# First raw-Bass version of a fused dense graph-attention layer with residual layernorm: resident adjacency, three-engine pipeline over 64 chunks, PE transposes and per-row statistics

A Trainium2 kernel in raw Bass, reviewed for correctness before it was run.

## The reference

~~~python
import numpy as np
import jax
import jax.numpy as jnp
def _softmax(x, axis=-1):
    return jax.nn.softmax(x, axis=axis)
def _gelu(x):
    return jax.nn.gelu(x, approximate=True)
def _silu(x):
    return jax.nn.silu(x)
def _sigmoid(x):
    return jax.nn.sigmoid(x)
def _layernorm(x, axis=-1, eps=1e-05):
    m = jnp.mean(x, axis=axis, keepdims=True)
    v = jnp.var(x, axis=axis, keepdims=True)
    return (x - m) / jnp.sqrt(v + eps)
def _scatter_add(tgt, idx, src, axis=0):
    return tgt.at[idx].add(src)
def _segment_sum(src, seg, n):
    return jax.ops.segment_sum(src, seg, n)
kernel_name = 'mk_adj_resnorm_d1_adj_r2_5f6a17'
def setup_inputs(seed: int=0):
    np.random.seed(seed)
    _w = jnp.asarray
    def _rec_inputs():
        import jax
        import jax.numpy as jnp
        _gk = jax.random.key(seed)
        x = -9.806e-05 + 1 * jax.random.normal(jax.random.fold_in(_gk, 1), (2048, 128), jnp.float32)
        _a = jax.random.bernoulli(jax.random.fold_in(_gk, 2), 0.00195312, (2048, 2048))
        _a = jnp.logical_or(_a, jnp.swapaxes(_a, -1, -2))
        _a = jnp.logical_or(_a, jnp.eye(2048, dtype=bool))
        _af = _a.astype(jnp.float32)
        _af = _af * jax.random.uniform(jax.random.fold_in(_gk, 3), (2048, 2048), jnp.float32, 0.05, 1)
        adj = _af
        return (x, adj)
    x, adj = _rec_inputs()
    def _L0_gnn_setup():
        import jax, jax.numpy as jnp
        import numpy as np
        N_NODE = 2048
        N_FEA_IN = 128
        N_FEA_OUT = 128
        key = jax.random.key(seed)
        k_x, k_a, k_w, k_att = jax.random.split(key, 4)
        stdv_w = 1.0 / np.sqrt(N_FEA_OUT)
        stdv_a = 1.0 / np.sqrt(2 * N_FEA_OUT)
        X = jax.random.normal(k_x, (N_NODE, N_FEA_IN), dtype=jnp.float32)
        A = jax.random.uniform(k_a, (N_NODE, N_NODE), dtype=jnp.float32)
        W = jax.random.uniform(k_w, (N_FEA_IN, N_FEA_OUT), minval=-stdv_w, maxval=stdv_w, dtype=jnp.float32)
        a = jax.random.uniform(k_att, (1, 2 * N_FEA_OUT), minval=-stdv_a, maxval=stdv_a, dtype=jnp.float32)
        return {'X': X, 'A': A, 'W': W, 'a': a}
    _L0_gnn_all = _L0_gnn_setup()
    _L0_gnn_in = {k: v for k, v in _L0_gnn_all.items() if k in ('W', 'a')}
    del _L0_gnn_all
    return {'x': x, 'adj': adj, 'L0_gnn_W': _L0_gnn_in['W'], 'L0_gnn_a': _L0_gnn_in['a']}
def reference(x, adj, L0_gnn_W, L0_gnn_a):
    import jax
    import jax.numpy as jnp
    def _L0_gnn_ref(X, A, W, a):
        import jax, jax.numpy as jnp
        import numpy as np
        N_NODE = 2048
        N_FEA_IN = 128
        N_FEA_OUT = 128
        XW = jnp.matmul(X, W)
        f = W.shape[1]
        s_col = jnp.matmul(XW, a[0, :f])
        s_row = jnp.matmul(XW, a[0, f:])
        Z1 = jax.nn.leaky_relu(s_row[:, None] + s_col[None, :], negative_slope=0.01)
        den = jnp.exp(Z1)
        num = jnp.matmul(A, den)
        att = jnp.where(num != 0, den / jnp.where(num != 0, num, 1.0), 0.0)
        H = jnp.matmul(A, jnp.matmul(att, XW))
        return H
    x = _layernorm(x + _L0_gnn_ref(x, adj, L0_gnn_W, L0_gnn_a), axis=-1)
    return x
_drawn_inputs = setup_inputs
def setup_inputs(seed=0):
    import zlib
    import numpy as np
    out = dict(_drawn_inputs(seed))
    spreads = {}
    factors = {}
    for name, (base, spread) in spreads.items():
        noise = np.random.default_rng([zlib.crc32(name.encode()), seed]).standard_normal(out[name].shape)
        drawn = base * np.exp(spread * noise) if base else spread * noise
        out[name] = jnp.asarray(drawn.astype(out[name].dtype))
    for name, factor in factors.items():
        out[name] = (out[name] * factor).astype(out[name].dtype)
    return out
~~~

## The kernel

A first version; none has passed the check yet.

The kernel keeps the transposed adjacency in SBUF and walks the 16 column blocks of the attention matrix in four 512-wide chunks. For each block it builds `den` from broadcast row and column scores, multiplies by the adjacency into PSUM banks 0-3, normalises on VectorE and accumulates `att @ XW` into banks 4-7. TensorE runs one chunk ahead, `den`, `att`, `dn` and `xwp` are double-buffered, and the middle block pairs run in per-engine `Fori` loops whose wait values come from the block index. A tail transposes B, multiplies by the adjacency again, transposes H, adds `x` and applies layernorm.

~~~python
import concourse.bass as bass
from concourse import mybir
from contextlib import ExitStack
P = 128
W = 512
FEAT = 128
def graph_attention_layernorm(nc, xT, x, adjT, w, a2, out):
    F32 = mybir.dt.float32
    ALU = mybir.AluOpType
    ACT = mybir.ActivationFunctionType
    N = x.shape[0]
    NB = N // P
    NC = N // W
    NP2 = NB // 2
    SLOPE = 0.01
    EPS = 1e-5
    ctx = ExitStack()
    with ctx:
        def sb(name, shape):
            return ctx.enter_context(nc.sbuf_tensor(name, shape, F32))
        def sem(name):
            return ctx.enter_context(nc.semaphore(name))
        AT = sb("AT", [P, NB, N])
        den0 = sb("den0", [P, NB, P])
        den1 = sb("den1", [P, NB, P])
        den = [den0, den1]
        rrow = sb("rrow", [P, N])
        crow = sb("crow", [P, N])
        xw = sb("xw", [P, NB, FEAT])
        xTs = sb("xTs", [P, N])
        att = sb("att", [P, 2, W])
        zt = sb("zt", [P, W])
        dn = sb("dn", [P, 2, W])
        safe = sb("safe", [P, W])
        xwp = sb("xwp", [P, 2, FEAT])
        ws = sb("ws", [P, FEAT])
        a2s = sb("a2s", [P, 2])
        acs = sb("acs", [P, 2, P])
        ones = sb("ones", [P, P])
        ident = sb("ident", [P, P])
        rc = sb("rc", [P, NB, 2])
        epst = sb("epst", [P, 1])
        stats = sb("stats", [P, NB, 6])
        mv = sb("mv", [P, NB, 2])
        rstd = sb("rstd", [P, NB])
        xwT = den1[:, :, :].rearrange("p b j -> p (b j)")
        BT = xTs
        B = den0
        HT = crow
        xs = den1
        y = xw
        ps = ctx.enter_context(nc.psum_tensor("ps", [P, 8, W], F32))
        num = [ps[:, c, :] for c in range(NC)]
        bt = [ps[:, NC + c, :] for c in range(NC)]
        s_in = sem("inputs_loaded")
        s_at = sem("adj_loaded")
        s_x = sem("x_loaded")
        s_pool = sem("constants_set")
        s_acs = sem("a_spread")
        s_p0 = sem("setup_products")
        s_e0 = sem("setup_evicted")
        s_lz = sem("den_exponent_ready")
        s_xwp = sem("xwp_ready")
        s_den = sem("den_ready")
        s_num = sem("num_ready")
        s_dz = sem("att_exponent_ready")
        s_dn = sem("att_den_ready")
        s_att = sem("att_ready")
        s_bt = sem("bt_added")
        s_v = sem("vector_steps")
        s_bts = sem("bt_evicted")
        s_tb = sem("b_transposed")
        s_bs = sem("b_evicted")
        s_ht = sem("ht_ready")
        s_hts = sem("ht_evicted")
        s_th = sem("h_transposed")
        s_var = sem("variances_ready")
        s_std = sem("std_ready")
        s_y = sem("y_ready")
        s_out = sem("stored")
        block = ctx.enter_context(nc.Block())
        PER_CHUNK = 5
        PER_BLOCK = NC * PER_CHUNK + 1
        def before(J, c):
            return J * PER_BLOCK + 1 + c * PER_CHUNK + (c > 0)
        def masked(J, c):
            return before(J, c) + PER_CHUNK
        @block.sync
        def _(sp):
            sp.dma_start(xTs[:, :], xT).then_inc(s_in, 16)
            sp.dma_start(ws[:, :], w).then_inc(s_in, 16)
            sp.dma_start(a2s[:, :], a2).then_inc(s_in, 16)
            for b in range(NB):
                sp.dma_start(AT[:, b, :], adjT[b * P:(b + 1) * P, :]).then_inc(s_at, 16)
            sp.wait_ge(s_num, NB * NC)
            sp.dma_start(xs[:, :, :], x.rearrange("(b p) f -> p b f", p=P)).then_inc(s_x, 16)
            for h in range(2):
                sp.wait_ge(s_y, h + 1)
                sp.dma_start(out.rearrange("(b p) f -> p b f", p=P)[:, h * 8:(h + 1) * 8, :],
                             y[:, h * 8:(h + 1) * 8, :]).then_inc(s_out, 16)
            sp.wait_ge(s_out, 32)
        @block.gpsimd
        def _(pool):
            nc.gpsimd.memset(ones[:, :], 1.0).then_inc(s_pool, 1)
            nc.gpsimd.memset(epst[:, :], EPS).then_inc(s_pool, 1)
            pool.wait_ge(s_pool, 2)
            nc.gpsimd.affine_select(out=ident[:, :], in_=ones[:, :], compare_op=ALU.is_equal, fill=0.0, base=0,
                                    pattern=[[-1, P]], channel_multiplier=1).then_inc(s_pool, 1)
        @block.tensor
        def _(pe):
            pe.wait_ge(s_in, 48)
            for c in range(NC):
                mm = nc.tensor.matmul(num[c], ws[:, :], xTs[:, c * W:(c + 1) * W], start=True, stop=True)
            mm.then_inc(s_p0, 1)
            for b in range(NB):
                mm = nc.tensor.matmul(bt[b // 4][:, (b % 4) * P:(b % 4 + 1) * P], xTs[:, b * P:(b + 1) * P], ws[:, :],
                                      start=True, stop=True)
            mm.then_inc(s_p0, 1)
            pe.wait_ge(s_e0, 1)
            pe.wait_ge(s_acs, 2)
            for c in range(NC):
                mm = nc.tensor.matmul(num[c], acs[:, 1, :], xwT[:, c * W:(c + 1) * W], start=True, stop=True)
            mm.then_inc(s_p0, 1)
            pe.wait_ge(s_e0, 2)
            for c in range(NC):
                mm = nc.tensor.matmul(bt[c], acs[:, 0, :], xwT[:, c * W:(c + 1) * W], start=True, stop=True)
            mm.then_inc(s_p0, 1)
            pe.wait_ge(s_e0, 3)
            for b in range(NB):
                mm = nc.tensor.matmul(num[0][:, 2 * b:2 * b + 2], xwT[:, b * P:(b + 1) * P], a2s[:, :],
                                      start=True, stop=True)
            mm.then_inc(s_p0, 1)
            pe.wait_ge(s_e0, 5)
            pe.wait_ge(s_at, 16 * NB)
            def add_bt(J, pu, c, t, first, last):
                if c == 0:
                    pe.wait_ge(s_xwp, J + 1)
                pe.wait_ge(s_att, t + 1)
                nc.tensor.matmul(bt[c], xwp[:, pu, :], att[:, c % 2, :],
                                 start=first, stop=last).then_inc(s_bt, 1)
            def pair(J0, first):
                for u in range(2):
                    pe.wait_ge(s_den, J0 + u + 1)
                    for c in range(NC):
                        t = (J0 + u) * NC + c
                        if not (first and u == 0):
                            pe.wait_ge(s_v, masked(J0 + u - 1, c))
                        for k in range(NB):
                            mm = nc.tensor.matmul(num[c], den[u][:, k, :], AT[:, k, c * W:(c + 1) * W],
                                                  start=(k == 0), stop=(k == NB - 1))
                        mm.then_inc(s_num, 1)
                        if not (first and u == 0 and c == 0):
                            pu, pc = (u, c - 1) if c else (u - 1, NC - 1)
                            add_bt(J0 + pu, pu % 2, pc, t - 1, first and pu == 0, False)
            pair(0, True)
            with pe.Fori(1, NP2) as p:
                pair(2 * p, False)
            add_bt(NB - 1, 1, NC - 1, NB * NC - 1, False, True)
            pe.wait_ge(s_pool, 3)
            pe.wait_ge(s_bts, 1)
            for b in range(NB):
                mm = nc.tensor.transpose(num[b // 4][:, (b % 4) * P:(b % 4 + 1) * P], BT[:, b * P:(b + 1) * P], ident[:, :])
            mm.then_inc(s_tb, 1)
            pe.wait_ge(s_bs, 1)
            for c in range(NC):
                for k in range(NB):
                    mm = nc.tensor.matmul(bt[c], B[:, k, :], AT[:, k, c * W:(c + 1) * W], start=(k == 0), stop=(k == NB - 1))
                mm.then_inc(s_ht, 1)
            for c in range(NC):
                pe.wait_ge(s_hts, c + 1)
                for b in range(4 * c, 4 * c + 4):
                    mm = nc.tensor.transpose(num[c][:, (b % 4) * P:(b % 4 + 1) * P], HT[:, b * P:(b + 1) * P], ident[:, :])
                mm.then_inc(s_th, 1)
        @block.scalar
        def _(act):
            act.wait_ge(s_p0, 1)
            nc.scalar.activation(xwT[:, :], ps[:, 0:4, :].rearrange("p c w -> p (c w)"), ACT.Identity).then_inc(s_e0, 1)
            act.wait_ge(s_p0, 2)
            act.wait_ge(s_e0, 1)
            nc.scalar.activation(xw[:, :, :].rearrange("p b f -> p (b f)"),
                                 ps[:, 4:8, :].rearrange("p c w -> p (c w)"), ACT.Identity).then_inc(s_e0, 1)
            def exps(J, u, first=False):
                if not first:
                    act.wait_ge(s_bt, (J - 1) * NC)
                nc.scalar.copy(xwp[:, u, :], xw[:, bass.ds(J, 1), :]).then_inc(s_xwp, 1)
                act.wait_ge(s_lz, J + 1)
                nc.scalar.activation(den[u][:, :, :], den[u][:, :, :], ACT.Exp).then_inc(s_den, 1)
            act.wait_ge(s_e0, 2)
            exps(0, 0, True)
            def pair(J0, first, last):
                for u in range(2):
                    for c in range(NC):
                        t = (J0 + u) * NC + c
                        act.wait_ge(s_dz, t + 1)
                        nc.scalar.activation(dn[:, c % 2, :], dn[:, c % 2, :], ACT.Exp).then_inc(s_dn, 1)
                        if c == 0 and not (last and u == 1):
                            exps(J0 + u + 1, 1 - u, first and u == 0)
            pair(0, True, False)
            with act.Fori(1, NP2 - 1) as p:
                pair(2 * p, False, False)
            pair(NB - 2, False, True)
            act.wait_ge(s_bt, NB * NC)
            nc.scalar.activation(BT[:, :], ps[:, 4:8, :].rearrange("p c w -> p (c w)"), ACT.Identity).then_inc(s_bts, 1)
            act.wait_ge(s_tb, 1)
            nc.scalar.activation(B[:, :, :].rearrange("p b f -> p (b f)"),
                                 ps[:, 0:4, :].rearrange("p c w -> p (c w)"), ACT.Identity).then_inc(s_bs, 1)
            for c in range(NC):
                act.wait_ge(s_ht, c + 1)
                nc.scalar.activation(HT[:, c * W:(c + 1) * W], bt[c], ACT.Identity).then_inc(s_hts, 1)
            act.wait_ge(s_var, 1)
            nc.scalar.activation(rstd[:, :], mv[:, :, 1], ACT.Sqrt, bias=epst[:, :]).then_inc(s_std, 1)
        @block.vector
        def _(dve):
            dve.wait_ge(s_pool, 2)
            dve.wait_ge(s_in, 48)
            for h in range(2):
                nc.vector.tensor_scalar(acs[:, h, :], ones[:, :], a2s[:, h:h + 1], None, ALU.mult).then_inc(s_acs, 1)
            dve.wait_ge(s_e0, 2)
            dve.wait_ge(s_p0, 3)
            nc.vector.tensor_copy(rrow[:, :], ps[:, 0:4, :].rearrange("p c w -> p (c w)")).then_inc(s_e0, 1)
            dve.wait_ge(s_p0, 4)
            nc.vector.tensor_copy(crow[:, :], ps[:, 4:8, :].rearrange("p c w -> p (c w)")).then_inc(s_e0, 1)
            dve.wait_ge(s_p0, 5)
            nc.vector.tensor_copy(rc[:, :, :].rearrange("p b t -> p (b t)"), ps[:, 0, 0:2 * NB]).then_inc(s_e0, 1)
            dve.wait_ge(s_e0, 5)
            def exponent(J, u, v):
                flat = den[u][:, :, :].rearrange("p b j -> p (b j)")
                for k in range(NB):
                    i = nc.vector.tensor_scalar(den[u][:, k, :], crow[:, bass.ds(J * P, P)], rc[:, k, 1:2], None, ALU.add)
                i.then_inc(s_v, 1)
                dve.wait_ge(s_v, v + 1)
                nc.vector.scalar_tensor_tensor(flat, flat, SLOPE, flat, ALU.mult, ALU.max).then_inc(s_lz, 1)
            exponent(0, 0, 0)
            def pair(J0, first, last):
                for u in range(2):
                    J = J0 + u
                    for c in range(NC):
                        t = J * NC + c
                        q = c % 2
                        cs = slice(c * W, (c + 1) * W)
                        v = before(J, c)
                        nc.vector.tensor_scalar(zt[:, :], rrow[:, cs], rc[:, bass.ds(J, 1), 0], None, ALU.add).then_inc(s_v, 1)
                        dve.wait_ge(s_v, v + 1)
                        nc.vector.scalar_tensor_tensor(dn[:, q, :], zt[:, :], SLOPE, zt[:, :],
                                                       ALU.mult, ALU.max).then_inc(s_dz, 1)
                        dve.wait_ge(s_num, t + 1)
                        nc.vector.tensor_scalar(zt[:, :], num[c], 0.0, None, ALU.is_equal).then_inc(s_v, 1)
                        dve.wait_ge(s_v, v + 2)
                        nc.vector.tensor_tensor(safe[:, :], zt[:, :], num[c], ALU.add).then_inc(s_v, 1)
                        dve.wait_ge(s_v, v + 3)
                        nc.vector.reciprocal(safe[:, :], safe[:, :]).then_inc(s_v, 1)
                        dve.wait_ge(s_dn, t + 1)
                        nc.vector.scalar_tensor_tensor(dn[:, q, :], num[c], 0.0, dn[:, q, :],
                                                       ALU.not_equal, ALU.mult).then_inc(s_v, 1)
                        dve.wait_ge(s_v, v + 5)
                        if not (first and u == 0 and c < 2):
                            dve.wait_ge(s_bt, t - 1)
                        nc.vector.tensor_tensor(att[:, q, :], dn[:, q, :], safe[:, :], ALU.mult).then_inc(s_att, 1)
                        if c == 0 and not (last and u == 1):
                            exponent(J + 1, 1 - u, v + PER_CHUNK)
            pair(0, True, False)
            with dve.Fori(1, NP2 - 1) as p:
                pair(2 * p, False, False)
            pair(NB - 2, False, True)
            dve.wait_ge(s_x, 16)
            v = 1 + NB * PER_BLOCK - 1
            for c in range(NC):
                dve.wait_ge(s_th, c + 1)
                for b in range(4 * c, 4 * c + 4):
                    nc.vector.tensor_tensor(y[:, b, :], xs[:, b, :], num[c][:, (b % 4) * P:(b % 4 + 1) * P],
                                            ALU.add).then_inc(s_v, 1)
                    v += 1
                    dve.wait_ge(s_v, v)
                    nc.vector.bn_stats(stats[:, b, :], y[:, b, :]).then_inc(s_v, 1)
                    v += 1
                    dve.wait_ge(s_v, v)
                    i = nc.vector.bn_aggr(mv[:, b, :], stats[:, b, :])
            i.then_inc(s_var, 1)
            dve.wait_ge(s_std, 1)
            nc.vector.reciprocal(rstd[:, :], rstd[:, :]).then_inc(s_v, 1)
            dve.wait_ge(s_v, v + 1)
            for b in range(NB):
                i = nc.vector.tensor_scalar(y[:, b, :], y[:, b, :], mv[:, b, 0:1], rstd[:, b:b + 1],
                                            ALU.subtract, ALU.mult)
                if b % 8 == 7:
                    i.then_inc(s_y, 1)
def kernel(x, adj, L0_gnn_W, L0_gnn_a):
    import numpy as np
    import concourse.bacc as bacc
    from concourse import mybir
    from concourse.bass_utils import run_bass_kernel_spmd
    a = np.asarray(L0_gnn_a)
    x = np.asarray(x)
    arrays = {
        "xT": np.ascontiguousarray(x.T),
        "x": np.ascontiguousarray(x),
        "adjT": np.ascontiguousarray(np.asarray(adj).T),
        "w": np.ascontiguousarray(L0_gnn_W),
        "a2": np.ascontiguousarray(a.reshape(2, FEAT).T),
    }
    nc = bacc.Bacc("TRN2", target_bir_lowering=False, num_devices=1)
    args = [nc.dram_tensor(n, v.shape, mybir.dt.from_np(v.dtype), kind="ExternalInput").ap() for n, v in arrays.items()]
    args.append(nc.dram_tensor("out", x.shape, mybir.dt.float32, kind="ExternalOutput").ap())
    graph_attention_layernorm(nc, *args)
    r = run_bass_kernel_spmd(nc, [arrays], core_ids=[0])
    return r.results[0]["out"]
~~~

## The check

The check is the build for the chip, then a run in the instruction-level simulator with its race detector on. The run must end, and the outputs must be finite and agree with the reference within bounds. The ways it can end:

A. it passes
B. a data race: two accesses to the same memory (SBUF, PSUM or DRAM) that nothing orders, a PSUM bank conflict among them
C. a semaphore race: a wait that different increments can meet, or an increment or clear that is not ordered with a wait and can change what the wait sees
D. deadlock or hang: instructions wait on each other for ever, whether the build finds the cycle, the simulator stops, or the run times out
E. NaN or inf turns up in an output or on the way
F. wrong values: finite, but they differ from the reference by more than the check allows
G. a read of memory that was never written or still holds another tile's data, or an access out of bounds
H. the build refuses the kernel: no space, an operand or instruction that the hardware rules do not allow, or a check of the builder such as low-precision accumulation
I. the chip stops the program with an error

## The review, before the run

**Semaphore arithmetic.** `s_v` rises once in `exponent(0)`. Each block then adds 4 chunks × 5 steps plus one for the next exponent, so `PER_BLOCK` = 21. `before(0,1)` = 7 matches 1 + 5 + 1, and `before(1,0)` = 22 matches 1 + 21. Block 15 builds no exponent, so the tail starts at 336, which is `1 + NB * PER_BLOCK - 1`. The tail adds 33, and the last wait is 369. `masked(J,c)` is the count after the third reader of `num[c]`, so `pe.wait_ge(s_v, masked(J0 + u - 1, c))` frees the bank correctly.

**Mixed producers.** Only `s_e0` has two incrementing engines. ACT makes increments 1 and 2, and DVE waits for 2 before adding 3 to 5, so no wait is ambiguous. Shared DMA semaphores are waited on only at full totals (48, 256, 32).

**Deadlock.** PE issues num(t), then bt(t-1). DVE at chunk t needs `s_num` t+1 and `s_bt` t-1. The second is bt(t-2), issued before num(t). ACT performs `Exp(dn)` before `exps(J+1)`. That helper waits for `s_bt` = 4J, met by bt(4J-1) after num(4J), which already has its `den`. Its `s_lz` wait follows DVE's chunk 4J. No cycle. PE runs p = 1..7; ACT and DVE run p = 1..6 plus a peeled pair. All reach 64 chunks.

**Buffers reused in flight.**
- `att[q]`: rewritten after `dve.wait_ge(s_bt, t - 1)`, so bt(t-2) has read it.
- `xwp[u]`: rewritten after `s_bt` ≥ (J-1)·4, which ends block J-2.
- `den[1-u]`: rewritten after `s_num` 4J+1, past all products of block J-1.
- `xwT` on `den1`: last PE read is `s_p0` 5, which DVE awaits.
- `xs` on `den1`: loaded after `s_num` 64.
- `B`, `BT`, `HT`, `y` on `den0`, `xTs`, `crow`, `xw`: earlier users are ordered through `s_bt`, `s_lz` and `s_th`.

**PSUM.** In setup, PE writes one half while ACT or DVE reads the other. In the loop, only PE touches banks 4-7, and DVE reads bank c only between `s_num` and the masked wait. `start=True` reaches each `bt` bank once, at J = 0, so later adds keep their bits. The `rc` and transpose groups sharing a bank are single matmuls. The Trainium skill's PSUM page says `first_mm` clears bits and leaves data.

**Stop flags.** Of the `att @ XW` accumulations, only `bt[3]` gets `stop=True`. `bt[0]` to `bt[2]` are read and restarted without one. The same page reports no observable effect of `last_mm` on hardware, so values are safe. A simulator check on open groups would object.

**Same-engine hazards.** Every DVE read-after-write has a wait. One write-after-read has none: the leaky-relu step reads `zt`, then `nc.vector.tensor_scalar(zt[:, :], num[c], 0.0, None, ALU.is_equal)` overwrites it, with only `s_num` between. VectorE is a strict FIFO (the skill's VectorE and PSUM pages), so this should hold. `safe` and `dn` are covered by later `s_v` waits.

**Space.** SBUF totals about 196,800 bytes per partition, under roughly 208 KiB usable. PSUM uses exactly eight banks.

**Operands.** `nc.scalar.copy(xwp[:, u, :], xw[:, bass.ds(J, 1), :])` pairs [128,128] with [128,1,128]. Element counts agree, but a strict shape check would refuse it. `rc[:, bass.ds(J, 1), 0]` is a pointer scalar at a register offset, another builder-dependent form. No VectorE instruction takes two PSUM inputs. ScalarE's sqrt bias is a tile, and `epst` is ordered through DVE and `s_var`.

**Layout and numerics.** `adjT` rows give num transposed, [j, i]. `rrow` plus `rc[...,0]` gives the matching `den`. `xwp` and `att` give B transposed, and both later transposes restore rows. Zero masking matches the reference. Everything is fp32. No element is read before it is written.

**Least trusted:** the `xwp` copy with its extra unit dimension, then the unclosed `bt` groups and the unguarded `zt` reuse.

A 0.57, B 0.10, C 0.03, D 0.03, E 0.02, F 0.04, G 0.04, H 0.15, I 0.02

Forecast: A.

## The result

The version failed with a data race.

~~~text
RaceCondition: Single-core race (core 0)
WRITE(zt) without proper synchronization with prior op READ(zt) which is DVE instruction #24, but this WRITE is only synchronized with DVE instructions through #23.
Prior Instruction I-772 : DVE TensorScalarPtr wait:S[vector_steps]>=2 out=[dt.float32@dn_set:[[1024, 128], [1, 512]]] in=[dt.float32@zt_set:[[512, 128], [1, 512]], 0.01, dt.float32@zt_set:[[512, 128], [1, 512]]] op0=AluOpType.mult reverse0=False op1=AluOpType.max reverse1=False apply_transpose=False is_tensor_scalar_addr=False is_scalar_tensor_tensor=True is_tensor_tensor_scan=False negate_second_output=False  update:S[att_exponent_ready]++1
Current Instruction I-774 : DVE TensorScalarPtr wait:S[num_ready]>=1 out=[dt.float32@zt_set:[[512, 128], [1, 512]]] in=[dt.float32@ps_set:[[4096, 128], [1, 512]], 0] op0=AluOpType.is_equal reverse0=False op1=AluOpType.bypass reverse1=False apply_transpose=False is_tensor_scalar_addr=False is_scalar_tensor_tensor=False is_tensor_tensor_scan=False negate_second_output=False  update:S[vector_steps]++1
~~~

## The repair

A later version passed the same check. Against the failing version:

~~~diff
--- before.py
+++ after.py
@@ -138,7 +138,7 @@
                 pe.wait_ge(s_att, t + 1)
                 nc.tensor.matmul(bt[c], xwp[:, pu, :], att[:, c % 2, :],
                                  start=first, stop=last).then_inc(s_bt, 1)
-            def pair(J0, first):
+            def pair(J0, first, last):
                 for u in range(2):
                     pe.wait_ge(s_den, J0 + u + 1)
                     for c in range(NC):
@@ -151,10 +151,11 @@
                         mm.then_inc(s_num, 1)
                         if not (first and u == 0 and c == 0):
                             pu, pc = (u, c - 1) if c else (u - 1, NC - 1)
-                            add_bt(J0 + pu, pu % 2, pc, t - 1, first and pu == 0, False)
-            pair(0, True)
-            with pe.Fori(1, NP2) as p:
-                pair(2 * p, False)
+                            add_bt(J0 + pu, pu % 2, pc, t - 1, first and pu == 0, last and pu == 1)
+            pair(0, True, False)
+            with pe.Fori(1, NP2 - 1) as p:
+                pair(2 * p, False, False)
+            pair(NB - 2, False, True)
             add_bt(NB - 1, 1, NC - 1, NB * NC - 1, False, True)
             pe.wait_ge(s_pool, 3)
             pe.wait_ge(s_bts, 1)
@@ -238,11 +239,14 @@
                         t = J * NC + c
                         q = c % 2
                         cs = slice(c * W, (c + 1) * W)
-                        v = before(J, c)
+                        v = before(J, c) - (last and u == 1 and c > 0)
                         nc.vector.tensor_scalar(zt[:, :], rrow[:, cs], rc[:, bass.ds(J, 1), 0], None, ALU.add).then_inc(s_v, 1)
                         dve.wait_ge(s_v, v + 1)
+                        if not (first and u == 0 and c == 0):
+                            dve.wait_ge(s_att, t)
                         nc.vector.scalar_tensor_tensor(dn[:, q, :], zt[:, :], SLOPE, zt[:, :],
                                                        ALU.mult, ALU.max).then_inc(s_dz, 1)
+                        dve.wait_ge(s_dz, t + 1)
                         dve.wait_ge(s_num, t + 1)
                         nc.vector.tensor_scalar(zt[:, :], num[c], 0.0, None, ALU.is_equal).then_inc(s_v, 1)
                         dve.wait_ge(s_v, v + 2)
~~~

## Which parts matter

Each of these was run through the same check:

- the repair without its part at lines 241 to 246 (from `v = before(J, c)`) of the failing version: failed with a data race, as before

## Why

The fault is a write-after-read on `zt` inside one chunk of the VectorE program.

`nc.vector.scalar_tensor_tensor(dn[:, q, :], zt[:, :], SLOPE, zt[:, :],` reads `zt` and signals only `s_dz`. VectorE then waits with `dve.wait_ge(s_num, t + 1)` and overwrites `zt` in `nc.vector.tensor_scalar(zt[:, :], num[c], 0.0, None, ALU.is_equal)`. VectorE never waits on `s_dz`.

The `s_num` wait does not cover the read indirectly. The product `num(t)` waits for `s_den`, which goes back to `s_lz`, and, in its queue, for earlier `s_v`, `s_att` and `s_xwp` values. None of these follows from the `s_dz` increment of chunk t. A wait in the chunk that does, `dve.wait_ge(s_dn, t + 1)`, comes after the overwrite and two more operations.

The message is block 0, chunk 0. The reader waits for `vector_steps` ≥ 2, which is `before(0,0)` + 1, and the writer waits for `num_ready` ≥ 1, which is t + 1 at t = 0. VectorE has issued 2 `acs` operations, 3 copies, and 16 + 1 operations in `exponent(0, 0, 0)`, making 22. The `zt` add is the 23rd and the leaky-relu the 24th, if waits are not numbered. The wait for 2 proves completion through #23, and nothing proves #24. Every later chunk runs the same code.

The line that orders the reported pair is `dve.wait_ge(s_dz, t + 1)`, placed after the reader and before the writer. It waits for the reader's own completion, so it is a real ordering and not just quiet for the checker. The run without the hunk at lines 241 to 246 still raced, so the TensorE changes do not cure it.

That hunk holds two more changes, which no run separates.

The subtraction in `v = before(J, c) - (last and u == 1 and c > 0)` removes a second fault, by arithmetic (not run). `before` adds one for an exponent after chunk 0, but block 15 builds none. Block 15 starts at 316, and chunk 0 takes `s_v` to 321. In chunk 1 the `zt` add makes it 322, and the next line, `dve.wait_ge(s_v, v + 1)`, asks for 323. Only VectorE increments `s_v`, and it stands at that wait, so it would hang. The race stops the run long before.

`dve.wait_ge(s_att, t)` orders the previous chunk's `att` multiply, which reads `dn` and `safe`. If the checker's "through #23" is cumulative, the `s_v` wait just before it already covers that multiply, because the `zt` add is later in the same queue. Whether the pass needs this line is not settled.

The TensorE hunks peel the last pair so that `bt[0]` to `bt[2]` also receive `stop=True`. They have nothing to do with the race. Whether the simulator would reject the unclosed groups is not settled, since no run restores them alone.

By the code, the `s_dz` wait and the corrected `v` are both needed; whether the two alone would pass was not run.

## On a chip

Nothing shown says that this overwrite does harm on a chip. The Trainium skill, page "VectorE: DVE Perf Modes", says the next VectorE operation starts once the pipe is empty, but that one which is not held starts earlier; by its model the overwrite is not held, since all the operands start in partition 0. The same page measures stale reads for a same-engine read-after-write with no wait and does not cover write-after-read, so whether the overwrite is harmless is not settled. The miscount in block 15 would, by the code's arithmetic, hang on a chip too.

## The review in hindsight

The review found the exact pair and then closed it: "VectorE is a strict FIFO (the skill's VectorE and PSUM pages), so this should hold." That assumes issue order counts as completion order for the race detector. The VectorE page does not call the queue a strict FIFO, and it warns that the drain does not make a same-engine read-after-write safe. The kernel itself puts a wait between nearly every pair of dependent VectorE operations, and this pair had none that covers the reader. It listed the `zt` reuse only third among the least trusted places and gave B 0.10.

The deadlock paragraph also ends too soon with "All reach 64 chunks." The semaphore paragraph checked the block 15 total of 336 but not the waits leading there. `masked(15,3)` is 316 + 15 + 1 + 5 = 337, one more than that total, and chunk 1 already waits for 323 with 322 reached.

The remark that `safe` and `dn` are covered by later `s_v` waits holds on the cumulative reading of the message. The unclosed `bt` groups were rightly noted, and the repair closes them.

## What to carry to other kernels

When a scratch buffer is overwritten on the engine that last read it, find a wait on the completion increment of the reader, or of a later compute operation in the same queue, or an explicit drain. A wait on another engine's result counts only if that result depends on the reader. Queue order alone did not satisfy the race detector here. When a run without a whole hunk fails, it shows that the hunk matters and not which of its lines does.
